# A change to a kernel

A Trainium2 kernel in Tile. Each change is traced through the code before it is run; then its result is given, and at the end why.

## The inputs

The reference program's inputs, by name, type and shape:

~~~text
x: float32 [1, 48, 48, 768]
L0_conv_qkv_w: float32 [768, 2304]
L0_conv_qkv_b: float32 [2304]
L0_conv_proj_w: float32 [768, 768]
L0_conv_proj_b: float32 [768]
L0_conv_rel_pos_h: float32 [95, 64]
L0_conv_rel_pos_w: float32 [95, 64]
L0_conv_ln1_g: float32 [768]
L0_conv_ln1_b: float32 [768]
L0_conv_ln2_g: float32 [768]
L0_conv_ln2_b: float32 [768]
L0_conv_mlp_w1: float32 [768, 3072]
L0_conv_mlp_b1: float32 [3072]
L0_conv_mlp_w2: float32 [3072, 768]
L0_conv_mlp_b2: float32 [768]
L1_conv_w1: float32 [2, 8, 96, 96]
L1_conv_b1: float32 [2, 8, 96]
L1_conv_w2: float32 [2, 8, 96, 96]
L1_conv_b2: float32 [2, 8, 96]
~~~

## The kernel

This version passes the check below. Parts that the changes do not touch are left out, as marked.

~~~python
from contextlib import ExitStack
from collections import deque
from functools import partial
import concourse.bass as bass
import concourse.tile as tile
from concourse import mybir
from concourse.bass import ds, ts
from concourse._compat import with_exitstack
F32 = mybir.dt.float32
F32R = mybir.dt.float32r
I32 = mybir.dt.int32
AF = mybir.ActivationFunctionType
# ... lines 13 to 16 left out
P = 128
HW = 48
T = HW * HW
NT = T // P
C = 768
NC = C // P
HD = 64
SG = 768
FF = 4 * C
# ... lines 26 to 29 left out
BS = C // NB
CH = C // 2
# ... lines 32 to 39 left out
def block_then_afno(
    ctx: ExitStack,
# ... lines 42 to 66 left out
):
# ... lines 68 to 73 left out
    const = ctx.enter_context(tc.tile_pool(name="const", bufs=1))
    ident = const.tile([P, P], F32, name="ident")
    vec = const.tile([P, V_N], F32, name="vec")
    eps = const.tile([P, 1], F32, name="eps")
    nc.vector.memset(eps, 1e-5)
# ... lines 79 to 82 left out
    dram = ctx.enter_context(tc.tile_pool(name="scratch", bufs=1, space=DRAM))
# ... lines 84 to 90 left out
    v_d = dram.tile([T, C], F32, name="v_d")
    oT = dram.tile([C, T], F32, name="oT")
    stat_d = [dram.tile([12, P], F32, name=f"stat_d{p}") for p in range(T // TB)]
    den_d = dram.tile([NC * (T // G), 2 * G], F32, name="den_d")
    big1 = ctx.enter_context(tc.tile_pool(name="big1", bufs=1))
    main = big1.tile([P, NT * C], F32, name="main")
    x1 = main.rearrange("p (t c) -> p t c", t=NT)
# ... lines 98 to 100 left out
    def normalise(pool, src, hat=None, made=None):
        stats = pool.tile([P, 2, 6], F32, name="stats")
        for i in range(2):
            nc.vector.bn_stats(stats[:, i, :], src[:, ts(i, C // 2)])
        mv = pool.tile([P, 2], F32, name="mv")
        nc.vector.bn_aggr(mv, stats.rearrange("p a b -> p (a b)"))
        rstd = pool.tile([P, 1], F32, name="rstd")
        nc.scalar.activation(rstd, mv[:, 1:2], AF.Sqrt, bias=eps)
        nc.vector.reciprocal(rstd, rstd)
        if hat is None:
            hat = pool.tile([P, C], F32, name="hat", bufs=4)
        last = nc.vector.tensor_scalar(hat, src, mv[:, 0:1], rstd, ALU.subtract, ALU.mult)
        if made is not None:
            made.append(last)
        return hat
    def transposed(psum, hats, dst, g, gcol, bcol, tag):
        for c in range(NC):
            tp = psum.tile([P, G], F32, name="tp", tag=tag)
            for i, hat in enumerate(hats):
                nc.tensor.transpose(tp[:, ts(i, P)], hat[:, ts(c, P)], ident)
            if c % 2:
                nc.scalar.activation(
                    dst[:, c, ts(g, G)], tp, AF.Identity, bias=col(bcol + c), scale=col(gcol + c)
                )
            else:
                nc.vector.tensor_scalar(
                    dst[:, c, ts(g, G)], tp, col(gcol + c), col(bcol + c), ALU.mult, ALU.add
                )
    def left(eng, a11, a12, a21, a22, s):
        eng.tensor_tensor(s[0], a21, a22, ALU.add)
        eng.tensor_tensor(s[1], s[0], a11, ALU.subtract)
        eng.tensor_tensor(s[2], a12, s[1], ALU.subtract)
        eng.tensor_tensor(a21, a11, a21, ALU.subtract)
    def right(eng, b11, b12, b21, b22, t):
        eng.tensor_tensor(t[0], b12, b11, ALU.subtract)
        eng.tensor_tensor(t[1], b22, t[0], ALU.subtract)
        eng.tensor_tensor(t[2], b21, t[1], ALU.subtract)
        eng.tensor_tensor(b12, b22, b12, ALU.subtract)
    def sums_of_tokens(xt, xs, piece=None):
# ... lines 140 to 142 left out
        for i, (dst, a, b) in enumerate(steps):
            if piece is None or piece == min(i, 2):
                nc.vector.tensor_tensor(dst, a, b, ALU.subtract)
    def parts_of_tokens(xt, xs, at=slice(None)):
# ... lines 147 to 152 left out
    with ExitStack() as flag_scope:
        flag_pool = flag_scope.enter_context(tc.tile_pool(name="flag", bufs=1))
# ... lines 155 to 161 left out
        with ExitStack() as att:
            cst = att.enter_context(tc.tile_pool(name="att_const", bufs=1))
            relT = cst.tile([P, 2, 2, 112], F32, name="relT")
            select = cst.tile([P, 2, P], F32R, name="select")
            r_pool = att.enter_context(tc.tile_pool(name="att_r", bufs=2))
            b_pool = att.enter_context(tc.tile_pool(name="att_b", bufs=3))
# ... lines 168 to 176 left out
            def two_parts(hi, lo, src):
# ... lines 178 to 184 left out
                nc.vector.tensor_tensor(lo, both, hi.bitcast(F32), ALU.subtract)
# ... lines 186 to 250 left out
            def constants(step):
# ... lines 252 to 257 left out
                else:
                    nc.vector.tensor_scalar(relT, relT, HD**0.5, None, ALU.mult)
                    nc.vector.tensor_copy(select, raw)
            def queries_keys_values(qkv):
# ... lines 262 to 276 left out
                wpool = qkv.enter_context(tc.tile_pool(name="qkv_w", bufs=1))
                stage = qkv.enter_context(tc.tile_pool(name="qkv_out", bufs=7))
                upool = qkv.enter_context(tc.tile_pool(name="qkv_u", bufs=2))
                ln1 = qkv.enter_context(tc.tile_pool(name="ln1", bufs=3))
                psum = qkv.enter_context(tc.tile_pool(name="ps_qkv", bufs=1, space=PSUM))
                small_banks(qkv.enter_context(tc.tile_pool(name="ps_q", bufs=1, space=PSUM)), 2)
                wv = wpool.tile([P, NC, C], F32, name="wv")
                wvs = wpool.tile([P, 3, 3, CH], F32, name="wvs")
                def weights_of_values(k):
                    nc.sync.dma_start(
                        out=wv[:, :, ts(k, CH)],
                        in_=qkv_w[:, ds(2 * C + k * CH, CH)].rearrange("(c p) f -> p c f", p=P),
# ... lines 289 to 295 left out
                def weights_of(pr, slot, behind=None):
                    w, ws = pairs[slot]
                    for i in range(2):
                        load = nc.sync.dma_start(
                            out=w[:, :, i],
                            in_=qkv_w[:, ds(i * C + pr * P, P)].rearrange("(c p) f -> p c f", p=P),
# ... lines 302 to 316 left out
                def arrive(g):
                    x3 = b_pool.tile([P, 3, C], F32, name="x3", tag="terms")
# ... lines 319 to 321 left out
                normalised = []
                def normal(t):
                    x3 = arrived[t // 3]
                    normalise(ln1, x3[:, t % 3], x3[:, t % 3], normalised)
                def gathered(p):
                    st = ln1.tile([P, 2, 6], F32, name="st", bufs=2)
                    nc.scalar.activation(st[:, 1], stats[p][:, 1], AF.Sqrt, bias=eps)
                    nc.vector.reciprocal(st[:, 1], st[:, 1])
                    nc.vector.tensor_copy(st[:, 0], stats[p][:, 0])
                    stats[p] = st
                def written(p):
                    bank = small_bank()
                    nc.tensor.transpose(
                        bank[:12, :P], stats[p].rearrange("p k t -> p (k t)"), ident
# ... lines 336 to 339 left out
                stats, spread = {}, {}
                def measured(t):
                    p, i = divmod(t, 6)
                    if i == 0:
                        stats[p] = ln1.tile([P, 2, 6], F32, name="stats_of", bufs=2)
                    src = arrived[t // 3][:, t % 3]
                    parts = ln1.tile([P, 2, 6], F32, name="stats")
                    for k in range(2):
                        nc.vector.bn_stats(parts[:, k, :], src[:, ts(k, C // 2)])
                    nc.vector.bn_aggr(stats[p][:, :, i], parts.rearrange("p a b -> p (a b)"))
# ... lines 350 to 363 left out
                def centred(p, c):
                    a = tokens[p][0][:, c]
                    nc.gpsimd.tensor_tensor(a, a, spread[p][:, 0], ALU.subtract)
                def scaled(p, c):
                    a = tokens[p][0][:, c]
                    nc.vector.scalar_tensor_tensor(
                        a, a, col(V_LN1G + c), spread[p][:, 1], ALU.mult, ALU.mult
                    )
                    nc.scalar.activation(a, a, AF.Identity, bias=col(V_LN1B + c))
                def token_sum(p, i):
# ... lines 374 to 379 left out
                    nc.vector.tensor_tensor(dst, a, b, ALU.subtract)
# ... lines 381 to 384 left out
                def channels_first(g):
                    xt, x3 = tokens[0][0], arrived[g]
                    for c0 in range(0, NC, 2):
# ... lines 388 to 393 left out
                        nc.vector.tensor_scalar(
                            xt[:, c0, ts(g % 2, G)], tp[0],
                            col(V_LN1G + c0), col(V_LN1B + c0), ALU.mult, ALU.add,
                        )
                        nc.scalar.activation(
                            xt[:, c0 + 1, ts(g % 2, G)], tp[1], AF.Identity,
                            bias=col(V_LN1B + c0 + 1), scale=col(V_LN1G + c0 + 1),
                        )
                def seven(product):
# ... lines 403 to 406 left out
                    m1 = upool.tile([P, G], F32, name="m1")
                    nc.scalar.copy(m1, made(0, 1, True))
                    u = upool.tile([P, G], F32, name="u")
                    nc.vector.tensor_tensor(u, made(1, 6, True), m1, ALU.add)
                    u7 = upool.tile([P, G], F32, name="u7")
                    nc.vector.tensor_tensor(u7, made(2, 7, True), u, ALU.add)
                    yield 2, 2, made(3, 5, True), u7
                    yield 1, 1, made(0, 2, False), None
                    yield 2, 1, made(2, 4, False), u
                    yield 1, 2, made(3, 3, False), u
                def queries_and_keys(p, pr, w, ws):
# ... lines 418 to 431 left out
                    for i, j, bank, other in seven(product):
                        bias = col((V_QB, V_KB)[i - 1] + pr)
                        o = stage.tile([P, G], F32, name="o")
                        if other is None:
                            nc.scalar.activation(o, bank, AF.Identity, bias=bias)
                        else:
                            nc.vector.scalar_tensor_tensor(o, bank, bias, other, ALU.add, ALU.add)
# ... lines 439 to 475 left out
                for p in range(T // TB):
                    work = [(0, pr) for pr in range(NC)] + [(1, i) for i in range(3)]
                    if p == 1:
                        work = work[NC:] + work[:NC]
                    elif p == 2:
                        work = work[:1] + work[NC:] + work[1:NC]
                    orders.append(work)
                pairs_left = [i for work in orders for kind, i in work if kind == 0]
                ahead = [weights_of(pairs_left.pop(0), i, normalised[2 + 2 * i]) for i in range(2)]
                slot = 0
                for p in range(T // TB):
# ... lines 487 to 490 left out
                    part_by_part = ExitStack()
                    part_by_part.enter_context(
                        tc.manual_schedule(
                            engines={
                                mybir.EngineType.DVE, mybir.EngineType.Activation,
                                mybir.EngineType.Pool,
# ... lines 497 to 499 left out
                    for n, (kind, i) in enumerate(orders[p]):
# ... lines 501 to 523 left out
                        if p < 2 and n in (2, 3):
                            for t in range(3):
                                measured(6 * (p + 1) + 3 * (n - 2) + t)
# ... lines 527 to 541 left out
                    part_by_part.close()
            with tc.manual_schedule(engines={mybir.EngineType.PE, mybir.EngineType.SP}):
                with ExitStack() as qkv:
                    queries_keys_values(qkv)
                psum = att.enter_context(tc.tile_pool(name="ps_att", bufs=1, space=PSUM))
                small_banks(psum, 1)
                kv_b = att.enter_context(tc.tile_pool(name="att_kv_b", bufs=1))
                o_pool = att.enter_context(tc.tile_pool(name="att_o", bufs=2))
# ... lines 550 to 602 left out
                def inverses(pr, c):
# ... lines 604 to 608 left out
                    nc.vector.reciprocal(rden, den[:ND, :32])
# ... lines 610 to 635 left out
                def scaled(keep):
                    while len(to_scale) > keep:
# ... lines 638 to 640 left out
                        nc.vector.tensor_tensor(
                            by_rows(o), by_blocks(ot), by_blocks(spread), ALU.mult
# ... lines 643 to 649 left out
                def between(pr, c, acc):
                    last = pr == NC - 1
                    work = {
# ... lines 653 to 656 left out
                    if last and c > 2:
                        work[5] += [partial(spread_out, 0), partial(scaled, 1), stored]
                    else:
                        work[5] += [partial(spread_out, 1), partial(scaled, 1)]
                    if c < 3:
                        work[0] = [partial(relative, pr, c + 3)]
                    elif not last and c < 5:
                        for n in range(3):
                            work.setdefault(n, []).append(partial(columns, pr + 1, 3 * (c - 3) + n))
                        if c == 4:
                            work[3] = [partial(relative, pr + 1, 0)]
                    elif not last:
                        work[0] = [partial(relative, pr + 1, 1)]
                        work[2] = [partial(relative, pr + 1, 2)]
                    if not last and c in (2, 3):
                        for n in range(3):
                            i = 3 * (c - 2) + n
                            work.setdefault(n + (1, 3)[c - 2], []).append(
                                partial(in_columns, pr + 1, i)
                            )
                    return work
                with tc.manual_schedule(
                    engines={mybir.EngineType.Activation, mybir.EngineType.DVE}
                ):
                    for pr in range(NC):
                        for c in range(T // G):
# ... lines 683 to 701 left out
                            work = between(pr, c, acc)
                            for i in range(6):
                                for what in work.get(i, ()):
# ... lines 705 to 709 left out
        ln2 = flag_scope.enter_context(tc.tile_pool(name="ln2", bufs=4))
        for i in range(4):
            ln2.tile([P, C], F32, name="hat")
        pj = flag_scope.enter_context(tc.tile_pool(name="proj", bufs=2))
        pws = pj.tile([P, 3, 3, CH], F32, name="pws", bufs=1)
        def residual(t):
            nc.sync.dma_start(out=x1[:, t, :], in_=x[ts(t, P), :])
            nc.gpsimd.tensor_tensor(x1[:, t, :], x1[:, t, :], pb, ALU.add)
# ... lines 718 to 727 left out
        def sum_of_weights(i):
            a11, a12, a21, a22 = weight_parts()
            s1, s2, s4 = (pws[:, i] for i in range(3))
            dst, a, b, op = (
                (s1, a21, a22, ALU.add), (s2, s1, a11, ALU.subtract),
                (s4, a12, s2, ALU.subtract), (a21, a11, a21, ALU.subtract),
# ... lines 734 to 740 left out
        def plainly(psum, u, og, after=None):
            for j in range(2):
                for k in range(2):
# ... lines 744 to 748 left out
                    half = x1[:, 2 * u + j, ts(k, CH)]
# ... lines 750 to 753 left out
        def projected(psum, pool, u, og, sums):
# ... lines 755 to 771 left out
            def half(j, k):
                return x1[:, 2 * u + j, ts(k, CH)]
# ... lines 774 to 790 left out
        EARLY, PAIRS = 4, NT // 2
        kept = {}
        with tc.tile_pool(name="ps_flag", bufs=1, space=PSUM) as psum, tc.tile_pool(
            name="ps_early", bufs=1, space=PSUM
        ) as psum_early, tc.tile_pool(name="proj_early", bufs=2) as pe, tc.manual_schedule(
            engines={
                mybir.EngineType.PE, mybir.EngineType.SP, mybir.EngineType.DVE,
                mybir.EngineType.Activation, mybir.EngineType.Pool,
            }
        ):
            og = {0: outputs(0, pj)}
            pb = pj.tile([P, C], F32, name="pb", bufs=1)
# ... lines 803 to 806 left out
            b2 = pj.tile([P, C], F32, name="b2_early", bufs=1)
# ... lines 808 to 814 left out
            nc.vector.tensor_tensor(both, within[:, 0:1], within[:, 1:2], ALU.mult)
# ... lines 816 to 829 left out
            line = psum.tile([1, P], F32, name="line")
# ... lines 831 to 847 left out
        with tc.If(safe < 1):
            with ExitStack() as att:
                xnT = main.rearrange("p (c t) -> p c t", c=NC)
                with tc.tile_pool(name="g_ln1", bufs=3) as ln1, tc.tile_pool(
                    name="g_ps_ln1", bufs=2, space=PSUM
                ) as psum:
                    for g in range(T // G):
                        hats = []
                        for i in range(3):
                            xi = ln1.tile([P, C], F32, name="g_xt")
                            nc.sync.dma_start(out=xi, in_=x[ts(3 * g + i, P), :])
                            hats.append(normalise(ln1, xi))
                        transposed(psum, hats, xnT, g, V_LN1G, V_LN1B, tag="m")
                psum = att.enter_context(tc.tile_pool(name="ps_gen", bufs=2, space=PSUM))
                cst = att.enter_context(tc.tile_pool(name="gen_const", bufs=1))
                w_pool = att.enter_context(tc.tile_pool(name="gen_w", bufs=1))
                q_pool = att.enter_context(tc.tile_pool(name="gen_q", bufs=1))
                p_pool = att.enter_context(tc.tile_pool(name="gen_p", bufs=2))
                s_pool = att.enter_context(tc.tile_pool(name="gen_s", bufs=2))
# ... lines 867 to 869 left out
                nc.vector.tensor_scalar(kb, vec[:, V_KB : V_KB + NC], HD**-0.5, None, ALU.mult)
# ... lines 871 to 873 left out
                for pr in range(NC):
                    w3 = []
                    for n, name in enumerate(("g_wq", "g_wk", "g_wv")):
                        w = w_pool.tile([P, NC, P], F32, name=name)
                        nc.sync.dma_start(
                            out=w,
                            in_=qkv_w[:, ds(n * C + pr * P, P)].rearrange("(c p) f -> p c f", p=P),
# ... lines 881 to 885 left out
                    for g in range(T // G):
# ... lines 887 to 891 left out
                        nc.scalar.activation(
                            k_aug[0][0:64, ts(g, G)], kp[0:64, :], AF.Identity,
                            bias=kb[0:64, pr : pr + 1], scale=HD**-0.5,
                        )
                        nc.vector.tensor_scalar(
                            k_aug[1][0:64, ts(g, G)], kp[64:128, :], HD**-0.5, kb[64:128, pr : pr + 1],
                            ALU.mult, ALU.add,
# ... lines 899 to 911 left out
                    for sg in range(T // SG):
# ... lines 913 to 916 left out
                        for i in range(2):
# ... lines 918 to 923 left out
                            nc.scalar.activation(
                                q_aug[0][0:64, ts(i, G)], qp[0:64, :], AF.Identity,
                                bias=vec[0:64, V_QB + pr : V_QB + pr + 1],
# ... lines 927 to 965 left out
                        for j in range(2):
                            for qt in range(SG // P):
# ... lines 968 to 986 left out
                                nc.scalar.activation(s, s, AF.Exp, bias=nmx, accum_out=den)
                                rden = s_pool.tile([P, 1], F32, name="rden")
                                nc.vector.reciprocal(rden, den)
                                diag = s_pool.tile([P, P], F32, name="diag")
                                nc.gpsimd.tensor_scalar(diag, ident, rden, None, ALU.mult)
# ... lines 992 to 1010 left out
                                nc.vector.tensor_tensor(ot[rows, :], op[rows, :], bc[rows, :], ALU.mult)
# ... lines 1012 to 1015 left out
            with tc.tile_pool(name="g_ps_proj", bufs=2, space=PSUM) as psum, tc.tile_pool(
# ... lines 1017 to 1027 left out
        in_order = ExitStack()
        in_order.enter_context(
            tc.manual_schedule(
                engines={mybir.EngineType.PE, mybir.EngineType.Pool, mybir.EngineType.SP}
            )
        )
        with tc.tile_pool(name="ps_proj", bufs=1, space=PSUM) as psum, tc.tile_pool(
            name="ps_turn", bufs=2, space=PSUM
        ) as psum_turn, tc.tile_pool(name="proj_late", bufs=2) as pl:
            hats, ogs = [], {EARLY: sums_of_outputs(pl, kept[EARLY])}
            for u in range(EARLY, PAIRS):
# ... lines 1039 to 1044 left out
                if n in (2, 3):
                    transposed(
                        psum_turn, hats[3 * (n - 2) :][:3], xt, n - 2, V_LN2G, V_LN2B, tag="t"
# ... lines 1048 to 1050 left out
                if n < 3:
                    for t in (2 * n, 2 * n + 1):
                        hats.append(normalise(ln2, x1[:, t, :]))
                        nc.gpsimd.tensor_tensor(x1[:, t, :], x1[:, t, :], b2, ALU.add)
    turn = ctx.enter_context(tc.tile_pool(name="turn", bufs=6))
    first_loads = []
    def load_frequencies(part, k0):
        block, n = PARTS[part]
        k, c = divmod(block * BS, CH)
        rows = z1[k].rearrange("(r k) c -> r k c", k=32)
        tiles = []
        for k in range(k0, min(k0 + 4, KW), 2):
            nk = min(2, KW - k)
            zi = turn.tile([P, C], F32, name="zi", tag="turn")
            zi = zi[: 2 * HW, : 2 * n * BS].rearrange("p (k c) -> p k c", k=2)
            nc.sync.dma_start(out=zi[:, :nk], in_=rows[:, k : k + nk, ds(c, n * BS)])
            tiles.append(zi)
        return tiles
    with ExitStack() as mlp:
        bias = mlp.enter_context(tc.tile_pool(name="mlp_const", bufs=1))
        b2 = bias.tile([P, C], F32, name="b2")
        rows_dft = bias.tile([P, 3, 8, 64], F32, name="rows_dft")
        psum = mlp.enter_context(tc.tile_pool(name="ps_mlp", bufs=1, space=PSUM))
        hpool = mlp.enter_context(tc.tile_pool(name="mlp_h", bufs=2))
        upool = mlp.enter_context(tc.tile_pool(name="mlp_u", bufs=2))
        apart = mlp.enter_context(tc.tile_pool(name="apart", bufs=1))
        apart.tile([P, 560], F32, name="apart")
        wpool = mlp.enter_context(tc.tile_pool(name="mlp_w", bufs=2))
        n_f = FF // FCH
        kept = {}
        ready_w = {}
        def weights(p, n):
            w = wpool.tile([P, NC, FCH], F32, name="w1")
            nc.sync.dma_start(
                out=w, in_=mlp_w1[:, ts(n, FCH)].rearrange("(c p) f -> p c f", p=P)
            )
            ws = wpool.tile([P, 3, 3, P], F32, name="w1s")
            a11, a12, a21, a22 = (w[:, ds(3 * j, 3), ts(i, P)] for i in range(2) for j in range(2))
            left(nc.gpsimd, a11, a12, a21, a22, [ws[:, i] for i in range(3)])
            v = wpool.tile([P, 2, C], F32, name="w2")
            nc.sync.dma_start(
                out=v, in_=mlp_w2[ts(n, FCH), :].rearrange("(j p) c -> p j c", p=P)
            )
            vs = wpool.tile([P, 3, CH], F32, name="w2s")
            right(
                nc.gpsimd, v[:, 0, :CH], v[:, 0, CH:], v[:, 1, :CH], v[:, 1, CH:],
                [vs[:, i] for i in range(3)],
            )
            ready_w[p, n] = a11, a12, a21, a22, ws, v, vs
        def hidden(p, n):
            a11, a12, a21, a22, ws, v, vs = ready_w.pop((p, n))
            h = hpool.tile([P, 2, TB], F32, name="hT")
            hs = hpool.tile([P, 3, G], F32, name="hs", bufs=1)
            kept[p, n] = h, hs, v, vs
            bank = [psum.tile([P, G], F32, name=f"h{i}") for i in range(4)]
            def product(i, a, b, start):
                for c in range(3):
                    nc.tensor.matmul(
                        bank[i], a[:, c, :], b[:, c, :],
                        start=(start and c == 0), stop=(c == 2), skip_group_check=not start,
                    )
            def gelu(i, k, src):
                nc.scalar.activation(
                    h[:, i, ts(k, G)], src, AF.Gelu, bias=col(V_B1 + 2 * n + i)
                )
            def summed(src, other, name, bufs=2):
                t = upool.tile([P, G], F32, name=name, bufs=bufs)
                nc.vector.tensor_tensor(t, src, other, ALU.add)
                return t
            b11, b21, t3, b22, t1, t2, t4 = parts_of_tokens(xt, xs)
            s1, s2, s4 = (ws[:, i] for i in range(3))
            product(0, a11, b11, True)
            m1 = upool.tile([P, G], F32, name="m1")
            nc.scalar.copy(m1, bank[0])
            product(1, s2, t2, True)
            u = summed(bank[1], m1, "u")
            yield
            product(2, a21, t3, True)
            u7 = summed(bank[2], u, "u7")
            product(3, s1, t1, True)
            gelu(1, 1, summed(bank[3], u7, "c", 3))
            yield
            product(0, a12, b21, False)
            gelu(0, 0, bank[0])
            product(2, a22, t4, False)
# ... lines 1136 to 1141 stand in the diff
            )
            yield
        acc = {}
        def added(p, n, i):
            h, hs, v, vs = kept[p, n]
            bank = [psum.tile([P, CH], F32, name=f"o{k}") for k in range(4)]
            if n == 0:
                acc[i] = upool.tile([P, CH], F32, name=f"acc{i}", bufs=1)
            a11, a12, s3, a22 = (
                h[:, f, ds(k * G + i * P, P)] for f, k in ((0, 0), (1, 0), (0, 1), (1, 1))
            )
            s1, s2, s4 = (hs[:, k, ts(i, P)] for k in range(3))
            b11, t3, b21, b22 = (v[:, f, ts(k, CH)] for f in range(2) for k in range(2))
            t1, t2, t4 = (vs[:, k] for k in range(3))
            t = 2 * (p * 3) + i
            x11, x12, x21, x22 = (
                x1[:, t + 3 * j, ts(k, CH)] for j in range(2) for k in range(2)
            )
            def product(k, a, b, start, *into):
                nc.tensor.matmul(bank[k], a, b, start=start, stop=True, skip_group_check=not start)
                for dst in into:
                    nc.vector.tensor_tensor(dst, bank[k], dst, ALU.add)
            nc.tensor.matmul(bank[0], a11, b11, start=True, stop=True)
            if n == 0:
                nc.vector.tensor_copy(acc[i], bank[0])
            else:
                nc.vector.tensor_tensor(acc[i], bank[0], acc[i], ALU.add)
            product(1, s2, t2, True, acc[i])
            product(2, s3, t3, True, x22)
            product(3, s1, t1, True, x22)
            product(0, a12, b21, False, x11)
            product(2, a22, t4, False, x21)
            product(3, s4, b22, False, x12)
            if n == n_f - 1:
                nc.vector.tensor_tensor(x21, x21, acc[i], ALU.add)
                nc.gpsimd.tensor_tensor(x12, x12, acc[i], ALU.add)
                nc.gpsimd.tensor_tensor(x22, x22, acc[i], ALU.add)
        def rows_forward(p):
            for k in range(2):
                for g in (2 * p, 2 * p + 1):
                    zp = []
                    for pair in (((0, 0), (0, 1)), ((0, 2), (1, 3)), ((1, 2), (1, 5)),
                                 ((1, 4), (2, 5)), ((2, 6), (2, 7))):
                        for i, r in pair:
                            if r // 2 == len(zp):
                                zp.append(psum.tile([P, CH], F32, name="zp", tag=f"o{len(zp)}"))
                            nc.tensor.matmul(
                                zp[r // 2][ts(r % 2, 64)], rows_dft[:, i, r],
                                x1[:, 3 * g + i, ts(k, CH)],
                                start=((i, r) not in ((1, 2), (2, 5))),
                                stop=((i, r) not in ((0, 2), (1, 5))), skip_group_check=True,
                            )
                    zt4 = turn.tile([P, 4, CH], F32, name="zt", bufs=2)
                    for a in range(4):
                        zt = zt4[:, a]
                        if p < 2:
                            nc.scalar.copy(zt, zp[a])
                        else:
                            balanced_copy(a, zt, zp[a])
                        nc.sync.dma_start(out=z1[k][ts(4 * g + a, P), :], in_=zt)
# ... lines 1202 to 1211 stand in the diff
                j, c = divmod(i, NC)
                tp = psum.tile([P, G], F32, name="tp2", tag=f"h{i % 4}")
                for k in range(3):
                    nc.tensor.transpose(tp[:, ts(k, P)], hats[3 * j + k][:, ts(c, P)], ident)
                nc.scalar.activation(
# ... lines 1217 to 1222 stand in the diff
                    nc.sync.dma_start(out=b2, in_=mlp_b2[0, :].partition_broadcast(P))
                    nc.sync.dma_start(out=rows_dft, in_=c_rows)
                work = hidden(p, n)
                for i in range(3):
# ... lines 1227 to 1236 stand in the diff
                added(p, n_f - 1, i)
            if p < 2:
                sums_of_tokens(xt, xs)
# ... lines 1240 to 1245 stand in the diff
        cst = sp.enter_context(tc.tile_pool(name="spec_const", bufs=1))
        zin = sp.enter_context(tc.tile_pool(name="spec_in", bufs=2))
        mid = sp.enter_context(tc.tile_pool(name="spec_mid", bufs=2))
        size = 0
        def view(rows, *shape):
            nonlocal size
            n = 1
            for k in shape:
                n *= k
            size += n
            names = "abc"[: len(shape)]
            dims = dict(zip(names, shape))
            return shared[:rows, ds(size - n, n)].rearrange(
                f"p ({' '.join(names)}) -> p {' '.join(names)}", **dims
            )
        a1 = view(BS, 2, NB, BS)
        a2 = view(BS, NB, 2, BS)
        d2 = view(2 * HW, NB, BS)
        a1d = view(BS, NB, BS)
        a1e = view(BS, NB, BS)
        irows = view(4 * KW, 6, P)
        icols = view(2 * HW, 2 * HW)
        cols = view(2 * HW, 2 * HW)
        d1 = cst.tile([BS, 2, NB], F32, name="d1")
        nc.sync.dma_start(out=cols, in_=c_cols)
        nc.sync.dma_start(out=a1, in_=fw1)
        nc.sync.dma_start(out=d1, in_=fb1)
        nc.sync.dma_start(out=a2, in_=fw2)
        for t in range(2):
            nc.sync.dma_start(
                out=d2[ts(t, HW)].rearrange("p n o -> p (n o)"),
                in_=fb2[t, :].partition_broadcast(HW),
            )
        nc.sync.dma_start(out=icols, in_=c_icols)
        nc.sync.dma_start(out=irows, in_=c_irows)
        nc.vector.tensor_tensor(a1d, a1[:, 1], a1[:, 0], ALU.subtract)
        nc.vector.tensor_scalar(a1e, a1[:, 1], -1.0, None, ALU.mult)
        nc.vector.tensor_tensor(a1e, a1e, a1[:, 0], ALU.subtract)
        z2_h = [z.rearrange("(r k) c -> r k c", k=KW) for z in z2]
        NBH = PARTS[0][1]
        def by_k(a):
            return a.rearrange("p (k h) -> p k h", h=HW)
        class Unit:
            def __init__(self, part, k0):
                self.part, self.k0 = part, k0
                self.block, self.nb = PARTS[part]
                self.nk = min(4, KW - k0)
                self.n = self.nk * HW
                self.zz = []
            def load(self):
                self.zi = first_loads.pop(0) if first_loads else load_frequencies(self.part, self.k0)
            def columns(self, i):
                if i == 0:
                    self.xf = mid.tile([BS, NBH, 2, 4, HW], F32, name="xf")
                if i >= self.nk:
                    return
                fp = psum.tile([BS, NBH, 2, HW], F32, name="fp", tag="f")
                for b in range(self.nb):
                    nc.tensor.matmul(
                        fp[:, b].rearrange("p t h -> p (t h)"), self.zi[i // 2][:, i % 2, ts(b, BS)], cols,
                        start=True, stop=True,
                    )
                balanced_copy(i, self.xf[:, : self.nb, :, i, :], fp[:, : self.nb])
            def first(self, i):
                if i == 0:
                    self.o1 = mid.tile([BS, NBH, 4, 3, HW], F32, name="o1")
                if i >= self.nb:
                    return
                b = self.block + i
                re, im = (
                    self.xf[:, i, t, : self.nk, :].rearrange("p k h -> p (k h)") for t in range(2)
                )
                both = mid.tile([BS, 4 * HW], F32, name="both", bufs=3)
                nc.vector.tensor_tensor(both[:, : self.n], re, im, ALU.add)
                l1 = psum.tile([BS, 4 * HW], F32, name="l1", tag="l1", bufs=1)
                lp = psum.tile([BS, 2, 4 * HW], F32, name="lp", tag="l")
                nc.tensor.matmul(lp[:, 0, : self.n], a1e[:, b], im, start=True, stop=True)
                nc.tensor.matmul(lp[:, 1, : self.n], a1d[:, b], re, start=True, stop=True)
                nc.tensor.matmul(
                    l1[:, : self.n], a1[:, 0, b], both[:, : self.n], start=True, stop=True
# ... lines 1326 to 1333 left out
                for t in range(2):
                    nc.scalar.activation(
                        self.o1[:, i, : self.nk, 1 + t], by_k(pre[:, t, : self.n]), AF.Relu,
                        bias=d1[:, t, b : b + 1],
                    )
                nc.gpsimd.tensor_scalar(
                    self.o1[:, i, : self.nk, 0], self.o1[:, i, : self.nk, 2], -1.0, None, ALU.mult
                )
            def second(self, i):
# ... lines 1343 to 1357 left out
                nc.gpsimd.tensor_tensor(flat, flat, cl, ALU.subtract)
# ... lines 1359 to 1394 left out
        def rows_back(part, g):
# ... lines 1396 to 1400 left out
            ):
# ... lines 1402 to 1414 left out
                y1 = x1[:, 3 * g + i, at]
                nc.vector.tensor_tensor(y1, rp[i], y1, ALU.add)
                if i == 2 or (part, g) == (len(PARTS) - 1, 5):
                    t0 = 0 if (part, g) != (len(PARTS) - 1, 5) else i
                    nc.sync.dma_start(
# ... lines 1420 to 1422 left out
                        in_=x1[:, 3 * g + t0 : 3 * g + i + 1, at],
                    )
                yield
# ... lines 1426 to 1439 left out
        for i in range(3):
            at_round(len(units) + 1, i, next, thirds)
        with tc.manual_schedule(engines={mybir.EngineType.PE}):
# ... lines 1443 to 1504 left out
def _laid_out(x, given):
# ... lines 1506 to 1526 left out
    arrays = {
        "x": np.asarray(x).reshape(T, C),
        "x_blocks": np.asarray(x).reshape(6, 8, 3, 16, C).transpose(0, 2, 1, 3, 4).reshape(T, C),
        "x_turned": np.asarray(x).reshape(6, 8, 3, 16, C).transpose(4, 0, 2, 1, 3).reshape(C, T),
# ... lines 1531 to 1535 left out
        "v_b": w["L0_conv_qkv_b"][None, 2 * C :],
# ... lines 1537 to 1545 left out
def kernel(x, **given):
# ... lines 1547 to 1561 left out
    args.append(nc.dram_tensor("out_0_dram", (T, C), F32, kind="ExternalOutput").ap())
# ... lines 1563 to 1565 left out
    return r.results[0]["out_0_dram"].reshape(1, HW, HW, C)
~~~

## The check

Each version is built for the chip and then run in the instruction-level simulator with its race detector on. The run must end, and the outputs must be finite and agree with the reference within bounds. A version can fail by a data race, a semaphore race, a deadlock, NaN or inf, wrong values, a read of memory that it has not written, or a refusal by the build. The simulator fills memory that was never written with NaN and refuses most reads of bytes that still belong to an earlier tile. Tile gives a tile its slot at its first write; tiles of one tag take their slots in the order in which the code first writes them, while other ready work may be reordered; a deadlock over slots is found when the kernel is built.

## Change 1, to the kernel above

~~~diff
--- before.py
+++ after.py
@@ -1136,6 +1136,7 @@
             gelu(1, 0, summed(bank[2], u, "c", 3))
             product(3, s4, b22, False)
             gelu(0, 1, summed(bank[3], u, "c", 3))
+            yield
             left(
                 nc.vector, h[:, 0, :G], h[:, 1, :G], h[:, 0, G:], h[:, 1, G:],
                 [hs[:, i] for i in range(3)],
@@ -1202,10 +1203,29 @@
                 if (p, k) == (2, 0):
                     first_loads.extend(load_frequencies(0, k0) for k0 in (0, 4))
         hats = {}
+        measures = {}
+        def measured(p, i):
+            if i == 0:
+                measures[p] = [
+                    upool.tile([P, 6, 2], F32, name="mv6", bufs=1),
+                    upool.tile([P, 6], F32, name="rstd6", bufs=1),
+                ]
+            stats = upool.tile([P, 2, 6], F32, name="stats")
+            for k in range(2):
+                nc.vector.bn_stats(stats[:, k, :], x1[:, 6 * p + i, ts(k, C // 2)])
+            nc.vector.bn_aggr(measures[p][0][:, i], stats.rearrange("p a b -> p (a b)"))
+            if i == 5:
+                mv, rstd = measures[p]
+                nc.scalar.activation(rstd, mv[:, :, 1], AF.Sqrt, bias=eps)
         def normalised(p, i):
             t = 6 * p + i
+            mv, rstd = measures[p]
+            if i == 0:
+                nc.vector.reciprocal(rstd, rstd)
             hats[i] = turn.tile([P, C], F32, name="hat2", tag="turn")
-            normalise(upool, x1[:, t, :], hats[i])
+            nc.vector.tensor_scalar(
+                hats[i], x1[:, t, :], mv[:, i, 0:1], rstd[:, i : i + 1], ALU.subtract, ALU.mult
+            )
             nc.gpsimd.tensor_tensor(x1[:, t, :], x1[:, t, :], b2, ALU.add)
         def turned(piece):
             for i in range(4 * piece, 4 * piece + 4):
@@ -1217,6 +1237,10 @@
                     xt[:, c, ts(j, G)], tp, AF.Identity, bias=col(V_LN2B + c), scale=col(V_LN2G + c)
                 )
         weights(0, 0)
+        part_by_part = ExitStack()
+        part_by_part.enter_context(
+            tc.manual_schedule(engines={mybir.EngineType.DVE, mybir.EngineType.Activation})
+        )
         for p in range(T // TB):
             for n in range(n_f):
                 if (p, n) == (0, 2):
@@ -1227,10 +1251,14 @@
                     next(work)
                     if n:
                         added(p, n - 1, i)
+                next(work)
                 if n < n_f - 1 and (p == 0 or n):
                     weights(p, n + 1)
-                if p < 2 and 4 <= n < 10:
-                    normalised(p + 1, n - 4)
+                if p < 2 and 3 <= n < 9:
+                    measured(p + 1, n - 3)
+                if p < 2 and n > 8:
+                    for i in range(2 * (n - 9), 2 * (n - 8)):
+                        normalised(p + 1, i)
             for i in range(3):
                 if p < 2:
                     turned(i)
@@ -1240,6 +1268,7 @@
                 for n in range(2):
                     weights(p + 1, n)
             rows_forward(p)
+        part_by_part.close()
         in_order.close()
     with ExitStack() as sp:
         psum = sp.enter_context(tc.tile_pool(name="ps_spec", bufs=2, space=PSUM))
~~~

### Trace

1. The diff, hunk by hunk.
- Hunk 1: an extra `yield` in `hidden` before `left(nc.vector, ...)`, which writes `hs` (bufs=1) and `h[:, 0, G:]`.
- Hunk 2: new `measured(p, i)` with `upool` tags `mv6` [P,6,2] and `rstd6` [P,6] (bufs=1) and `stats` (bufs=2). `normalised` now reads `mv`, `rstd` in place of calling `normalise`, and still writes `hat2` (tag `turn`, bufs=6).
- Hunk 3: DVE and Activation go under `tc.manual_schedule` for the MLP loop.
- Hunk 4: a fourth `next(work)`; `measured` at n=3..8; `normalised` at n=9..11, two per trip.
- Hunk 5: `part_by_part.close()`.

2. Constants. `w` is [P, NC, FCH] and is cut as `ts(i, P)` for i in 0..1; `v` has j=2. So FCH=256 and n_f=3072/256=12. CH=384. `t = 6 * p + i` with NT=18 gives three values of p, TB=768, G=384.

3. Does the generator have enough yields? `hidden` now has four: after `u`, after `gelu(1, 1, ...)`, the new one, and the final one after `left`. Three `next` calls in the `i` loop plus one after it make four, so no StopIteration is raised and `left` is traced by the fourth call.

4. New order within trip n≥1: segment 1, `added(p, n-1, 0)`, segment 2, `added(p, n-1, 1)`, segment 3 (to `gelu(0, 1, ...)`), `added(p, n-1, 2)`, then `left`. In the old order `left` of n was traced before `added(p, n-1, 2)`, although `hs` has one slot and `added(p, n-1, 2)` reads `hs` of n-1 through `s2`, `s1`, `s4`. With DVE held to program order, that old order would form a cycle: `left` would need the release of the old `hs`, whose last reader `product(3, s4, b22, ...)` needs bank `o3` read by a DVE add placed behind `left`. The new `yield` removes it: all readers of `hs`(n-1), and the DVE adds they depend on, now precede `left` of n.

5. `hs` is created by `tile()` at the start of `hidden(p, n)` while `hs`(n-1) is still read. The slot is given at first write, which is in `left`, so the early call costs nothing. `added(p, n, 0)` reads `s3 = h[:, 0, G + ...]` after `left` overwrote it as `a21`; it is traced in trip n+1, behind `left`.

6. Other slots under fixed order on PE, DVE, ACT, Pool and SP.
- `hT` bufs=2: h(n) is first written by `gelu(1, 1)` in segment 2 and needs h(n-2), last read in `added(p, n-2, 2)` during trip n-1.
- `c` bufs=3, `u`, `u7`, `m1` bufs=2: each is read within its own `hidden`, before the reuse.
- `h0`..`h3`: bank[0] of n is written in segment 1, its predecessor last read by `gelu(0, 0, bank[0])` in trip n-1.
- `w2`, `w2s` bufs=2: `weights(p, n + 1)` needs the slot of n-1, last read in `added(p, n-1, 2)`, traced just before. At `weights(p + 1, 0..1)` the tiles of n=10 and 11 were read by the tail `added(p, n_f - 1, i)`.
- `acc{i}` bufs=1: rewritten at `added(p+1, 0, i)`, after the final reads in the tail of p.
Every release precedes the write that needs it, so no cycle arises here.

7. Tag `turn`, six slots. For p=0: `normalised(1, 0..1)` at n=9 (`range(0, 2)`), `2..3` at n=10, `4..5` at n=11, `range(4, 6)`. Six tiles are live, and `turned(0..2)` reads them all in the tail of p=0. For p=1 the next six are written at n=9..11, after those reads. `zi` tiles of the same tag come at (p,k)=(2,0): `load_frequencies` for k0=0 and 4 gives at most two tiles each, after `turned` in p=1's tail. The count fits.

8. Who writes `mv6` and `rstd6` before they are read? `measured(p+1, n-3)` runs i=0 at n=3 to i=5 at n=8. Each `bn_aggr` writes `mv[:, i]`, two elements, so all 12 are written by n=8. `stats` gets both halves from two `bn_stats`. At i=5 the Sqrt reads `mv[:, :, 1]`, six variances with step 2, and writes all six of `rstd`. At n=9 the reciprocal runs once, at i=0, before the first `tensor_scalar`. Nothing is read unwritten.

9. bufs=1 reuse: `measures[2]` is first written at p=1, n=3 (`mv6`) and n=8 (`rstd6`); the readers of `measures[1]` ended at p=0, n=11. Closed by trace order.

10. Values. `bn_aggr` yields mean then variance, as `mv[:, 0:1]` and `mv[:, 1:2]` in `normalise`. `mv[:, i, 0:1]` and `rstd[:, i : i + 1]` are both fp32 [P,1] SBUF pointer scalars starting at partition 0, so the same-dtype rule for two pointer scalars holds. The result (x - mean) / sqrt(var + eps) is unchanged. The strided ACT input is a free-dimension step of 2 elements inside the row.

11. Are the statistics taken from the right state of `x1`? `measured(1, i)` reads tiles 6..11. During p=0 `added` writes t=i and i+3, tiles 0..5 only. The `b2` add on tile 6+i comes in `normalised`, after the `tensor_scalar` and after `measured`. For p=1: reads 12..17, `added` writes 6..11. `b2` is loaded at (0,2), and first read at (0,9). The first `added(1, 0, ·)` onto tiles 6..11 comes after their `b2` adds. Statistics and normalisation both see the pre-bias value.

12. Same-engine hazards. The Trainium skill, "VectorE: DVE Perf Modes", states that a [P,1] scalar written by the previous DVE op is read stale unless a semaphore separates them. The reciprocal on `rstd` directly precedes the `tensor_scalar` that uses it. Both are tile accesses outside any critical section, so Tile records the read-after-write and emits the wait. The same nested `manual_schedule` form over DVE and Activation appears in `queries_keys_values`, with a reciprocal followed by DVE work. The body of `manual_schedule` is not printed.

13. Table switch: the Sqrt at n=8 sits between Gelu activations; the Trainium skill, "ScalarE: Activation LUTs", says the back end places a load before each activation that needs one. This is time only.

14. Space. Removed from `upool`: `mv` and `rstd`, two slots each. Added: `mv6` 48 B and `rstd6` 24 B, one slot each. `stats` keeps its shape. There is no meaningful growth, and PSUM tags are untouched.

15. Closing order. `part_by_part` opens after `in_order` and closes before it, so the nesting is proper. `rows_forward` runs under the fixed order too: each `zp` on `o0`..`o3` follows the tail adds, and `zt` (bufs=2) is released by DMAs issued directly behind its copies. `balanced_copy` is left out.

16. Weighing. No unwritten read, wrong index or slot cycle was found. The riskiest access is the first write of single-slot `hs` in `left` under fixed DVE order, closed by the new `yield` with `next(work)` after `added(p, n - 1, i)`. Residual risk lies in a build-time deadlock from unprinted lines. The forecast is a pass.

Verdict before the run: it passes the check (chance of passing: 85 in 100).

### Result

The version passed the check. It also gave the right result on a Trainium2 chip.

## Why change 1 passed

A near version deadlocked:

~~~text
DeadlockException: Deadlock detected!
Tile w2_35452 (needed by I-35453, InstDMACopy from kernel.py::1091) is waiting for a slot of tag 'w2' (without tag= or offset=, a tile's tag is its name) of pool 'mlp_w' (bufs=2); all of that tag's slots are held by w2_35271, w2_35334.
Tile hs_35342 (needed by I-35422, InstTensorTensor from kernel.py::130) is waiting for a slot of tag 'hs' (without tag= or offset=, a tile's tag is its name) of pool 'mlp_h' (bufs=1); all of that tag's slots are held by hs_35281.
If the tiles on a line above must be live at the same time, raise bufs= for their tag or give some of them another tag.
  line 1590, in kernel: with _tile.TileContext(nc) as tc:
~~~

From that version to this one:

~~~diff
--- before.py
+++ after.py
@@ -1137,4 +1137,5 @@
             product(3, s4, b22, False)
             gelu(0, 1, summed(bank[3], u, "c", 3))
+            yield
             left(
                 nc.vector, h[:, 0, :G], h[:, 1, :G], h[:, 0, G:], h[:, 1, G:],
@@ -1251,4 +1252,5 @@
                     if n:
                         added(p, n - 1, i)
+                next(work)
                 if n < n_f - 1 and (p == 0 or n):
                     weights(p, n + 1)
~~~

The weak place is `hs`, which has one slot (`bufs=1`), once DVE is held to traced order by `tc.manual_schedule`. The rule comes from the code and the message: with `bufs=1`, a tile gets its slot at its first write, after every reader of the previous tile of that tag is done. `hs` of trip n is first written in `left`, by `eng.tensor_tensor(s[0], a21, a22, ALU.add)`.

In the near version `left` was traced before `added(p, n - 1, 2)`. That call reads the old `hs` on PE up to `product(3, s4, b22, False, x12)`, which writes bank 3 a second time and so follows the DVE add of `product(3, s1, t1, True, x22)`. That add stood behind `left`, which waited for the slot. This matches hs_35342, needed by I-35422, waiting on hs_35281. The `w2` line is likely a consequence: w2_35452 waits because the stalled `added` still reads `v` of n-1. Found at build time, that deadlock gave no program.

The original kernel had the same traced order, but DVE was outside the manual schedule (the printed `in_order` names PE, Pool and SP), so Tile could run the adds before `left`.

The added `yield` and the `next(work)` after the loop of `added` put `left` behind all readers of the old `hs`.

The trace in hindsight. Step 4 decided it: it named the `hs` cycle that the near version's message shows, and the `yield` that removes it. Step 6 covered `w2`, whose wait appears in the same message.

One detail of step 6 is false: the tail `added(p, n_f - 1, i)` reads only the `w2` and `w2s` tiles of n=11, while those of n=10 are last read by `added(p, n - 1, 2)` in trip n=11. Both reads are traced before `weights(p + 1, n)`, so the conclusion of the step holds.

Step 2 took TB=768 and G=384 by inference, since their definitions are left out. Step 11 rested on printed lines: the diff shows `if (p, n) == (0, 2):` and the kernel shows the load of `b2` under it. Steps 12 and 15 rested on the unprinted `manual_schedule` and `balanced_copy`. The result settles the doubt of step 16: no build-time deadlock came from unprinted lines. The check and the run on the chip both gave the right result with the reciprocal directly before its `tensor_scalar`.

To carry over. When a change puts an engine under `tc.manual_schedule`, find the first write of each `bufs=1` tile on that engine and check that every reader of the previous tile, and every instruction on the same engine that those readers wait for, is traced before it.
